# A change to a kernel

A Trainium2 kernel in Tile for eight cores. Each change is traced through the code before it is run; then its result is given, and at the end why.

## The inputs

From the reference program:

~~~python
kernel_name = 'mk_adaln_d1_jaxref_r4_151434'
_drawn_inputs = setup_float32
def setup_float32(seed: int=0):
    np.random.seed(seed)
    _w = jnp.asarray
    def _L0_attn_setup():
        import jax, jax.numpy as jnp
        import numpy as np
        import math
        B, S, DIM, HEADS = (2, 512, 256, 16)
        def _alibi_slopes(n_heads):
            def pow2_slopes(n):
                start = 2 ** (-2 ** (-(math.log2(n) - 3)))
                return [start * start ** i for i in range(n)]
            if math.log2(n_heads).is_integer():
                slopes = pow2_slopes(n_heads)
            else:
                closest = 2 ** math.floor(math.log2(n_heads))
                slopes = pow2_slopes(closest)
                slopes += pow2_slopes(2 * closest)[0::2][:n_heads - closest]
            return np.asarray(slopes, dtype=np.float32).reshape(n_heads, 1, 1)
        key = jax.random.key(0)
        k1, k2, k3 = jax.random.split(key, 3)
        x = jax.random.normal(k1, (B, S, DIM), dtype=jnp.float32)
        W_qkv = jax.random.normal(k2, (3 * DIM, DIM), dtype=jnp.float32) * 0.02
        W_o = jax.random.normal(k3, (DIM, DIM), dtype=jnp.float32) * 0.02
        return {'x': x, 'W_qkv': W_qkv, 'W_o': W_o}
    _L0_attn_in = _L0_attn_setup()
    def _L0_ffn_setup():
        import jax, jax.numpy as jnp
        import numpy as np
        D_MODEL = 256
        D_HIDDEN = 1024
        N_EXPERTS = 8
        B, S = (2, 512)
        key = jax.random.key(0)
        ks = jax.random.split(key, 4)
        sd = 1.0 / np.sqrt(D_MODEL)
        sh = 1.0 / np.sqrt(D_HIDDEN)
        return {'x': jax.random.normal(ks[0], (B, S, D_MODEL), dtype=jnp.float32), 'Wg': jax.random.normal(ks[1], (D_MODEL, N_EXPERTS), dtype=jnp.float32) * sd, 'bg': jnp.zeros((N_EXPERTS,), dtype=jnp.float32), 'W1': jax.random.normal(ks[2], (N_EXPERTS, D_MODEL, D_HIDDEN), dtype=jnp.float32) * sd, 'b1': jnp.zeros((N_EXPERTS, D_HIDDEN), dtype=jnp.float32), 'W2': jax.random.normal(ks[3], (N_EXPERTS, D_HIDDEN, D_MODEL), dtype=jnp.float32) * sh, 'b2': jnp.zeros((N_EXPERTS, D_MODEL), dtype=jnp.float32)}
    _L0_ffn_in = _L0_ffn_setup()
    _L0_c = _w((lambda *s: np.random.randn(*s).astype(np.float32) * 0.05)(2, 256))
    _L0_wmod = _w((lambda *s: np.random.randn(*s).astype(np.float32) * 0.05)(256, 6 * 256) * 256 ** (-0.5))
    _d = {'L0_attn_x': _L0_attn_in['x'], 'L0_attn_W_qkv': _L0_attn_in['W_qkv'], 'L0_attn_W_o': _L0_attn_in['W_o'], 'L0_ffn_Wg': _L0_ffn_in['Wg'], 'L0_ffn_bg': _L0_ffn_in['bg'], 'L0_ffn_W1': _L0_ffn_in['W1'], 'L0_ffn_b1': _L0_ffn_in['b1'], 'L0_ffn_W2': _L0_ffn_in['W2'], 'L0_ffn_b2': _L0_ffn_in['b2'], 'L0_c': _L0_c, 'L0_wmod': _L0_wmod}
    _x0 = _d['L0_attn_x']
    _d['L0_attn_x'] = jax.random.normal(jax.random.fold_in(jax.random.key(0), 1), (2, 2048, 256), dtype=_x0.dtype)
    del _x0
    return _d
def setup_float32(seed=0):
    import zlib
    import numpy as np
    out = dict(_drawn_inputs(seed))
    spreads = {'L0_ffn_bg': (0.0, 0.1), 'L0_ffn_b1': (0.0, 0.465), 'L0_ffn_b2': (0.0, 0.321)}
    factors = {'L0_attn_W_qkv': 3.097, 'L0_attn_W_o': 3.676}
    for name, (base, spread) in spreads.items():
        noise = np.random.default_rng([zlib.crc32(name.encode()), seed]).standard_normal(out[name].shape)
        drawn = base * np.exp(spread * noise) if base else spread * noise
        out[name] = jnp.asarray(drawn.astype(out[name].dtype))
    for name, factor in factors.items():
        out[name] = (out[name] * factor).astype(out[name].dtype)
    return out
def setup_inputs():
    return {k: jnp.asarray(v).astype(jnp.bfloat16) for k, v in setup_float32(0).items()}
~~~

## The kernel

This version passes the check below. Parts that the changes do not touch are left out, as marked.

~~~python
import numpy as np
import ml_dtypes
import concourse.bass as bass
from concourse import mybir
BF = mybir.dt.bfloat16
F32 = mybir.dt.float32
AF = mybir.ActivationFunctionType
OP = mybir.AluOpType
AX = mybir.AxisListType
ET = mybir.EngineType
NPBF = ml_dtypes.bfloat16
B, S, D, H, HD = 2, 2048, 256, 16, 16
E, HID = 8, 1024
CAP = 128
EPS = 1e-5
SLOPES = [2.0 ** (-0.5 * (h + 1)) for h in range(H)]
NB = [1, 1, 2, 2, 3, 4, 6, 8, 16, 16, 16, 16, 16, 16, 16, 16]
def input_shard_spec():
    return {
        "L0_attn_x": ("core_a", None, None),
        "L0_c": ("core_a", None),
    }
def head_units(nb):
    groups = [(j,) for j in range(8)] + [(8, 9), (10, 11), (12, 13, 14, 15)]
    units = []
    for grp in groups:
        unit, o = [], 0
        for j in grp:
            if j < nb:
                unit.append((j, o, 512 - 32 * j))
                o += 512 - 32 * j
        if unit:
            units.append(unit)
    return units
def rounds_of(t):
    banks = [(t, g, u) for g in range(4) for u in head_units(NB[4 * t + g])]
    banks.sort(key=lambda z: (z[2][0][0], z[1]))
    return [banks[i:i + 2] for i in range(0, len(banks), 2)]
def consts(nc):
    c = {}
    c["ident"] = np.eye(128, dtype=np.float32)
    c["tri"] = np.triu(np.ones((128, 128), np.float32))
    c["ones"] = np.ones((128, 128), np.float32)
    c["slots"] = np.tile(np.concatenate([2.0 ** e * (128 + np.arange(CAP)) for e in range(E)]), (128, 1))
    c["pow2"] = np.tile(2.0 ** np.arange(E), (128, 1))
    c["ramp"] = np.tile(np.arange(8, 0, -1, dtype=np.float32), (128, 1))
    c["blk8"] = np.array([[float(p // 16 == h) for h in range(8)] for p in range(128)], np.float32)
    pos = np.arange(S, dtype=np.float64)
    bias = np.zeros((4, 4, 2, S), np.float32)
    for t in range(4):
        for g in range(4):
            v = (-np.float32(SLOPES[4 * t + g]) * pos).astype(np.float32)
            hi = v.astype(NPBF).astype(np.float32)
            lo = (v - hi).astype(NPBF).astype(np.float32)
            for part, val in enumerate((hi, lo)):
                bias[t, g, part] = val
    c["blk"] = np.array([[float(p // 32 == g and p % 32 < 16) for g in range(4)] for p in range(128)], np.float32)
    c["eye32"] = np.tile(np.eye(32, dtype=np.float32), (4, 1))
    order = ["ident", "eye32", "tri", "ones", "pow2", "ramp", "blk", "blk8", "slots"]
    offs, o = {}, 0
    for n in order:
        offs[n] = (o, c[n].shape[1])
        o += c[n].shape[1]
    big = np.concatenate([c[n] for n in order], 1).astype(NPBF)
    p = np.arange(128)[None, :]
    i = np.arange(128)[:, None] % 32
    mask = np.stack([np.where(p > 4 * i + r, -30000.0, 0.0) for r in range(4)]).astype(np.float32)
    colv = np.zeros((128, 1), np.float32)
    for g in range(4):
        colv[32 * g + 16] = 1.0
        colv[32 * g + 17] = 1.0
    pos = np.arange(128)
    mk = np.array([[float(j >= NB[h]) for h in range(8)] for j in range(16)], np.float32).reshape(1, 128).repeat(128, 0)
    mq = np.stack([np.stack([(128 * u + pos >= 32 * NB[h]) for h in range(8)], 1) for u in range(4)], 1)
    mq = mq.astype(np.float32).reshape(128, 32)
    lim = np.zeros((128, 16), np.float32)
    for h in range(8):
        lim[:, h] = -SLOPES[h] * 128 * NB[h] - np.log1p(-np.exp(-SLOPES[h])) + np.log(2.0 ** 14) + 0.5
    lim[:, 8:12] = [1e25, -1e-34, CAP + 0.5, 1.0]
    f = np.concatenate([np.eye(128, dtype=np.float32), colv, lim, mk, mq], 1)
    k = np.arange(512)[None, :]
    maskx = np.stack([np.where(k > 4 * pos[:, None] + r, -1e30, 0.0) for r in range(4)]).astype(np.float32)
    return (nc.inline_tensor(maskx.astype(NPBF), "cmaskx"), nc.inline_tensor(big, "cbig"), offs, nc.inline_tensor(bias.astype(NPBF), "cbias"),
            nc.inline_tensor(mask.astype(NPBF), "cmask"), nc.inline_tensor(f, "cf32"))
def kernel(tc, ins, outs):
    nc = tc.nc
    x, Wqkv, Wo = ins["L0_attn_x"], ins["L0_attn_W_qkv"], ins["L0_attn_W_o"]
    Wg, bg, W1, b1 = ins["L0_ffn_Wg"], ins["L0_ffn_bg"], ins["L0_ffn_W1"], ins["L0_ffn_b1"]
    W2, b2, cc_, wmod = ins["L0_ffn_W2"], ins["L0_ffn_b2"], ins["L0_c"], ins["L0_wmod"]
    out = outs[0]
    maskx_d, cbig_d, offs, cbias_d, cmask_d, cf_d = consts(nc)
    with tc.sbuf_pool(name="w", bufs=1) as wp, tc.sbuf_pool(name="tmp", bufs=3) as tp, \
            tc.sbuf_pool(name="pp", bufs=6) as pp, tc.psum_pool(name="ps", bufs=1) as ps, \
            tc.tile_pool(name="dr", bufs=1, space=bass.MemoryType.DRAM) as dr:
        def sb(shape, dt, name, tag=None):
            return wp.tile(shape, dt, name=name, tag=tag or name)
        def big():
            return ps.tile([128, 2, 512], F32, name="S", tag="S", bufs=3)
        def bigb():
            return ps.tile([128, 2, 512], BF, name="Sb", tag="S", bufs=3)
        def small():
            return ps.tile([128, 512], F32, name="O", tag="O", bufs=1)
        def accum():
            return ps.tile([128, 512], F32, name="A", tag="A", bufs=1)
        pid = nc.sync.partition_id()
        r = pid % 4
        cT = sb([128, 2], BF, "cT")
        cbig = sb([128, cbig_d.shape[1]], BF, "cbig")
        cf = sb([128, cf_d.shape[1]], F32, "cf")
        maskt = sb([128, 128], BF, "maskt")
        xq = sb([128, 4, D], BF, "xq")
        xk = [sb([128, 4, D], BF, f"xk{c}") for c in range(4)]
        wqn = sb([128, 6, D], BF, "wqn")
        wm = sb([128, 2, 6 * D], BF, "wm")
        won = sb([128, 2, D], BF, "won")
        w1 = sb([128, E, 2, HID], BF, "w1")
        w2 = sb([128, E, 8, D], BF, "w2")
        wg = sb([128, 2, E], BF, "wg")
        bgr = sb([1, E], BF, "bgr")
        b1n = sb([64, 128], BF, "b1n")
        b2b = sb([128, E, D], BF, "b2b")
        KT = [sb([128, S], BF, f"KT{t}") for t in range(4)]
        KW = [128 * max(NB[4 * t:4 * t + 4]) for t in range(4)]
        for t in range(4):
            (nc.vector if t < 2 else nc.gpsimd).memset(KT[t][:, 0:KW[t]], 0.0)
        xv = x[0].rearrange("(t p r) d -> p t r d", r=4, p=128)
        xkv = x[0].rearrange("(t p) d -> p t d", p=128)
        nc.scalar.dma_start(out=xk[0][:], in_=xkv[:, 0:4, :])
        nc.scalar.dma_start(out=cT[:], in_=cc_[0].rearrange("(k p) -> p k", p=128), allow_slow_non_contiguous=True)
        nc.scalar.dma_start(out=cbig[:, 0:160], in_=cbig_d[:, 0:160])
        nc.sync.dma_start(out=xq[:].unsqueeze(2), in_=xv[:, :, bass.ds(r, 1), :])
        nc.scalar.dma_start(out=wm[:, :, 0:512], in_=wmod.rearrange("(k p) n -> p k n", p=128)[:, :, 0:512])
        nc.scalar.dma_start(out=cf[:], in_=cf_d[:, :])
        nc.sync.dma_start(out=wqn[:], in_=Wqkv.rearrange("(b p) d -> p b d", p=128))
        nc.sync.dma_start(out=cbig[:, 160:], in_=cbig_d[:, 160:])
        for t in range(2):
            for g in range(4):
                nc.sync.dma_start(out=KT[t][32 * g + 16:32 * g + 18, 0:KW[t]], in_=cbias_d[t, g, :, 0:KW[t]])
        nc.sync.dma_start(out=maskt[:].unsqueeze(1), in_=cmask_d.rearrange("m p i -> p m i")[:, bass.ds(r, 1), :])
        for c in range(1, 4):
            nc.sync.dma_start(out=xk[c][:], in_=xkv[:, 4 * c:4 * c + 4, :])
        nc.sync.dma_start(out=wm[:, :, 512:], in_=wmod.rearrange("(k p) n -> p k n", p=128)[:, :, 512:])
        for t in range(2, 4):
            for g in range(4):
                nc.sync.dma_start(out=KT[t][32 * g + 16:32 * g + 18, 0:KW[t]], in_=cbias_d[t, g, :, 0:KW[t]])
        nc.sync.dma_start(out=won[:], in_=Wo.rearrange("(b p) d -> p b d", p=128))
        nc.sync.dma_start(out=wg[:], in_=Wg.rearrange("(k p) e -> p k e", p=128))
        nc.sync.dma_start(out=bgr[:], in_=bg[:].unsqueeze(0))
        nc.sync.dma_start(out=b1n[:], in_=b1.rearrange("e (c p) -> (e c) p", p=128))
        nc.sync.dma_start(out=b2b[:], in_=b2[:, :].unsqueeze(0).to_broadcast([128, E, D]))
        for e in range(E):
            nc.sync.dma_start(out=w1[:, e], in_=W1[e].rearrange("(k p) h -> p k h", p=128))
            nc.sync.dma_start(out=w2[:, e], in_=W2[e].rearrange("(c p) d -> p c d", p=128))
        def cst(n):
            o, w = offs[n]
            return cbig[:, o:o + w]
        ident, tri, ones, slots = cst("ident"), cst("tri"), cst("ones"), cst("slots")
        ramp, pow2, blk, blk8 = cst("ramp"), cst("pow2"), cst("blk"), cst("blk8")
        eye32 = cst("eye32")
        identf, colv = cf[:, 0:128], cf[:, 128:129]
        wqkT = sb([128, 2, 8, 128], BF, "wqkT")
        wvT = sb([128, 2, D], BF, "wvT")
        negh = sb([128, 8], F32, "negh")
        hTq = sb([128, 2, 512], BF, "hTq")
        hTa = sb([128, 4, 2, 512], BF, "hTa")
        hT = [hTa[:, c] for c in range(4)]
        QT = [sb([128, 512], BF, f"QT{t}") for t in range(4)]
        Va = sb([128, 4, 4, H, 32], BF, "Va")
        V = [Va[:, c] for c in range(4)]
        OnT = sb([128, 4, 512], BF, "OnT")
        th = sb([128, 2], F32, "th")
        sil = sb([128, 2], F32, "sil")
        sparts = sb([128, 2, 3], BF, "sparts")
        res = sb([128, 2], F32, "res")
        modT = sb([128, 12], F32, "modT")
        gaT = sb([128, 2], F32, "gaT")
        sbT, cbT = modT[:, 6:8], modT[:, 8:10]
        gb = sb([128, D], F32, "gb")
        spb = sb([128, 2, 3, 128], BF, "spb")
        wop = sb([128, 2, 4, 4, 32], BF, "wop")
        woT = sb([128, 4, D + 3 * E], BF, "woT")
        w3 = sb([128, 2, 3, E], BF, "w3")
        w2f = sb([128, 4, E], F32, "w2f")
        xqT = sb([128, 2, 512], BF, "xqT")
        wk8 = sb([128, 2, 128], BF, "wk8")
        cs = sb([128, E], F32, "cs")
        nm = sb([128, 160], F32, "nm")
        wgf = sb([128, 2, E], F32, "wgf")
        wgm = sb([128, 2, E], F32, "wgm")
        sb3 = sb([128, 2, 3], BF, "sb3")
        sbB = sb([128, 2, 3, 128], BF, "sbB")
        lgb = sb([128, E], F32, "lgb")
        b1T = sb([128, 64], F32, "b1T")
        def mod_cols(lo, hi):
            pm = small()
            for n in range(lo, hi):
                for k in range(2):
                    nc.tensor.matmul(pm[:, 3 * n:3 * n + 3], wm[:, k, 128 * n:128 * n + 128], sparts[:, k, :],
                                     start=(k == 0), stop=(k == 1))
            nc.vector.tensor_reduce(modT[:, lo:hi], pm[:, 3 * lo:3 * hi].rearrange("p (n t) -> p n t", t=3), AX.X, OP.add)
        def gate(dst, src, shape, nm):
            sg = tp.tile(shape, F32, name="sg" + nm, tag="yt" if nm == "b" else "sga", bufs=2)
            nc.vector.tensor_scalar(sg[:], src, 0.0, 2.0, OP.is_ge, OP.mult)
            ab = tp.tile(shape, F32, name="ab" + nm, tag="yt" if nm == "b" else "aba", bufs=2)
            cp = tp.tile(shape, F32, name="cp" + nm, bufs=1)
            nc.vector.tensor_copy(cp[:], src)
            nc.vector.scalar_tensor_tensor(ab[:], cp[:], -1.0, cp[:], OP.mult, OP.max)
            nc.vector.tensor_scalar(ab[:], ab[:], 0.25, None, OP.max)
            nc.vector.scalar_tensor_tensor(dst, sg[:], -1.0, ab[:], OP.add, OP.mult)
        def ln_stats(src, nt, nm):
            st = tp.tile([128, nt, 6], F32, name="st" + nm, bufs=4 if nm == "2" else 3)
            mv = tp.tile([128, nt, 2], F32, name="mv" + nm, bufs=4 if nm == "2" else 3)
            for t in range(nt):
                nc.vector.bn_stats(st[:, t, :], src[:, t, :])
            for t in range(nt):
                nc.vector.bn_aggr(mv[:, t, :], st[:, t, :])
            return mv, nt, nm
        def ln_rs(mv, nt, nm):
            ve = tp.tile([128, nt], F32, name="ve" + nm, bufs=4 if nm == "2" else 3)
            nc.vector.tensor_scalar(ve[:], mv[:, :, 1], EPS, None, OP.add)
            rs = tp.tile([128, nt], F32, name="rs" + nm, bufs=4 if nm == "2" else 3)
            nc.gpsimd.tensor_tensor(rs[:], ve[:], negh[:, 0:nt], OP.pow)
            return mv, rs, nt, nm
        def ln_nb(mv, rs, nt, nm):
            nb_ = tp.tile([128, nt], F32, name="nb" + nm, bufs=4 if nm == "2" else 3)
            nc.vector.scalar_tensor_tensor(nb_[:], mv[:, :, 0], -1.0, rs[:], OP.mult, OP.mult)
            return rs, nb_
        def ln_fin(*a):
            return ln_nb(*ln_rs(*a))
        def ln_norm(src, rs, nb_, engs):
            xn = tp.tile([128, 4, D], BF, name="xn", bufs=3)
            for t in range(4):
                engs[t].tensor_scalar(xn[:, t, :], src[:, t, :], rs[:, t:t + 1], nb_[:, t:t + 1], OP.mult, OP.add)
            return xn
        def ln_T(xn, dst, pts=None):
            if pts is None:
                pt = ps.tile([128, 2, 512], BF, name="pt", tag="O", bufs=1)
                halves = [pt[:, 0, :], pt[:, 1, :]]
            else:
                halves = [p[:] for p in pts]
            for dh in range(2):
                for t in range(4):
                    nc.tensor.transpose(halves[dh][:, 128 * t:128 * t + 128], xn[:, t, 128 * dh:128 * dh + 128], ident)
            for dh in range(2):
                if pts is not None and dh == 0:
                    nc.scalar.activation(dst[:, dh, :], halves[dh], AF.Identity, bias=modT[:, dh:dh + 1], scale=modT[:, 2 + dh:3 + dh])
                else:
                    nc.vector.tensor_scalar(dst[:, dh, :], halves[dh], modT[:, 2 + dh:3 + dh], modT[:, dh:dh + 1], OP.mult, OP.add)
        def q_proj(t, pq=None, act=False):
            pq = pq or small()[:]
            for dh in range(2):
                nc.tensor.matmul(pq, wqkT[:, dh, t, :], hTq[:, dh, :], start=(dh == 0), stop=(dh == 1))
            if act:
                nc.scalar.activation(QT[t][:], pq, AF.Identity, bias=colv, scale=HD ** -0.5)
            else:
                nc.vector.tensor_scalar(QT[t][:], pq, HD ** -0.5, colv, OP.mult, OP.add)
        def k_proj(t, c, pk=None, full=False):
            w = 512 if full else min(512, KW[t] - 512 * c)
            if w <= 0:
                return
            pk = pk or small()[:]
            for dh in range(2):
                nc.tensor.matmul(pk[:, 0:w], wqkT[:, dh, 4 + t, :], hT[c][:, dh, 0:w], start=(dh == 0), stop=(dh == 1))
            cs = slice(512 * c, 512 * c + w)
            nc.vector.tensor_tensor(KT[t][:, cs], pk[:, 0:w], KT[t][:, cs], OP.add)
        def v_proj(c, half):
            pv = small()
            for uu in range(2):
                u = 2 * half + uu
                for dh in range(2):
                    nc.tensor.matmul(pv[:, 256 * uu:256 * uu + 256], hT[c][:, dh, 128 * u:128 * u + 128],
                                     wvT[:, dh, :], start=(dh == 0), stop=(dh == 1))
            nc.vector.tensor_copy(V[c][:, 2 * half:2 * half + 2, :, 0:16].rearrange("p u h c -> p (u h) c"),
                                  pv[:].rearrange("p (h c) -> p h c", c=16))
        rounds = [rd for t in range(4) for rd in rounds_of(t)]
        S_, P_, acc_, den_, norms = {}, {}, {}, {}, []
        left = {t: sum(NB[4 * t:4 * t + 4]) for t in range(4)}
        leftq = {q: 16 for q in range(4)}
        rmax, rmin = sb([128, 4], F32, "rmax"), sb([128, 4], F32, "rmin")
        due, step = [[] for _ in range(80)], [0]
        seen = {(t, g): 0 for t in range(4) for g in range(4)}
        def qk(n):
            rd = rounds[n]
            S_[n] = sp = big()
            for i in range(4):
                for a, (t, g, u) in enumerate(rd):
                    if i < len(u):
                        j, o, w = u[i]
                        nc.tensor.matmul(sp[:, a, o:o + w], KT[t][32 * g:32 * g + 32, 128 * j:128 * j + 128],
                                         QT[t][32 * g:32 * g + 32, 32 * j:512], start=True, stop=False)
                for a, (t, g, u) in enumerate(rd):
                    if i < len(u):
                        o = u[i][1]
                        nc.tensor.matmul(sp[:, a, o:o + 32], maskt[32 * g:32 * g + 32, :], eye32[32 * g:32 * g + 32, :],
                                         start=False, stop=True)
            P_[n] = P = pp.tile([128, 2, 512], BF, name="P")
            fill = [u[-1][1] + u[-1][2] for _, _, u in rd]
# ... lines 298 to 302 left out
        def pv(ns):
            todo = []
            for i in range(4):
                for n in ns:
                    for a, (t, g, u) in enumerate(rounds[n]):
                        if i < len(u):
                            todo.append((n, a, t, g, u[i]))
            todo.sort(key=lambda z: z[2])
            for n, a, t, g, (j, o, w) in todo:
# ... lines 312 to 326 left out
        def compact(t, src):
            da = dr.tile([4, 512], F32, name=f"da{t}")
            cd = sb([128, 16], F32, f"cd{t}")
            nc.sync.dma_start(out=da[:], in_=src.rearrange("(g c) q -> g c q", c=32)[:, 16, :])
            nc.sync.dma_start(out=cd[:], in_=da[:].rearrange("g (a k) -> (g a) k", k=16))
            return cd
        def extremes(t, cd):
            nc.vector.tensor_reduce(rmax[:, t:t + 1], cd[:], AX.X, OP.max)
            nc.vector.tensor_reduce(rmin[:, t:t + 1], cd[:], AX.X, OP.min)
        def norm_start(t, src):
            cd = compact(t, src[:])
            if t < 2:
                due[max(step[0] + 2, 14 + 4 * t)].append(lambda: norm_mid(t, src, cd))
                return
            for q in range(4):
                due[step[0] + 1 + q].append(lambda q=q: norm_q(t, src, q))
            due[step[0] + 5].append(lambda: (nc.vector.reciprocal(cd[:], cd[:]), extremes(t, cd)))
        def norm_q(t, src, q):
            qs = slice(128 * q, 128 * q + 128)
            dq = tp.tile([128, 128], F32, name="dq", bufs=2)
            nc.vector.stream_shuffle(dq[:], src[:, qs], [16] * 32)
            nc.vector.reciprocal(dq[:], dq[:])
            nc.gpsimd.tensor_tensor(OnT[:, t, qs], src[:, qs], dq[:], OP.mult)
        def norm_mid(t, src, cd):
            nc.vector.reciprocal(cd[:], cd[:])
            extremes(t, cd)
            db = dr.tile([4, 512], F32, name=f"db{t}")
            bd = tp.tile([128, 512], F32, name="bd", bufs=1)
            nc.sync.dma_start(out=db[:].rearrange("g (a k) -> (g a) k", k=16), in_=cd[:])
            for g in range(4):
                nc.sync.dma_start(out=bd[32 * g:32 * g + 32, :], in_=db[g:g + 1, :].to_broadcast([32, 512]))
            due[step[0] + 4].append(lambda: nc.gpsimd.tensor_tensor(OnT[:, t, :], src[:], bd[:], OP.mult))
        def quarter(q):
            cs = slice(128 * q, 128 * q + 128)
# ... lines 361 to 363 left out
            aq = tp.tile([128, 128], F32, name="aq", bufs=2)
            nc.vector.tensor_copy(aq[:], acc_[3][:, cs])
            def rest():
                nc.vector.stream_shuffle(dq, aq[:], [16] * 32)
                nc.vector.reciprocal(dq, dq)
                nc.vector.tensor_tensor(OnT[:, 3, cs], aq[:], dq, OP.mult)
            norms.append(rest)
            if q == 0:
                due[step[0] + 3].append(lambda: run(route_a(0, small())))
                for later in (4, 5, 6):
                    due[step[0] + later].append(lambda: [next(chains[0], None) for _ in range(3)])
        def prep_ga():
            mod_cols(4, 6)
            gate(gaT[:], modT[:, 4:6], [128, 2], "a")
            for n in range(2):
                nc.vector.tensor_scalar(wop[:, n, :, :, 0:16].rearrange("p t g c -> p (t g) c"),
                                        won[:, n, :].rearrange("p (h c) -> p h c", c=16), gaT[:, n:n + 1], None, OP.mult)
        def prep_wo(half):
            pwo = ps.tile([128, 512], BF, name="pwo", tag="O", bufs=1)
            for tt in range(2):
                for n in range(2):
                    nc.tensor.transpose(pwo[:, 256 * tt + 128 * n:256 * tt + 128 * n + 128],
                                        wop[:, n, 2 * half + tt].rearrange("p g c -> p (g c)"), ident)
            nc.vector.tensor_copy(woT[:, 2 * half:2 * half + 2, 0:D], pwo[:].rearrange("p (t n) -> p t n", n=D))
        def prep_b():
            mod_cols(6, 10)
            nc.vector.tensor_scalar(modT[:, 8:10], modT[:, 8:10], 1.0, None, OP.add)
            nc.gpsimd.tensor_copy(wgf[:], wg[:])
            for k in range(2):
                nc.gpsimd.tensor_scalar(wgm[:, k, :], wgf[:, k, :], cbT[:, k:k + 1], None, OP.mult)
            split3([w3[:, :, i, :] for i in range(3)], wgm[:], [128, 2, E], "w")
            split3([sb3[:, :, i] for i in range(3)], sbT, [128, 2], "s")
            nc.gpsimd.tensor_copy(sbB[:], sb3[:].unsqueeze(3).to_broadcast([128, 2, 3, 128]))
        def split3(parts, src, shape, nm_):
            rest = tp.tile(shape, F32, name="sp" + nm_, bufs=1)
            nc.gpsimd.tensor_copy(parts[0], src)
            nc.gpsimd.tensor_tensor(rest[:], src, parts[0], OP.subtract)
            nc.gpsimd.tensor_copy(parts[1], rest[:])
            nc.gpsimd.tensor_tensor(rest[:], rest[:], parts[1], OP.subtract)
            nc.gpsimd.tensor_copy(parts[2], rest[:])
        def prep_lgb():
            plb = small()
            for k in range(2):
                for i in range(3):
                    nc.tensor.matmul(plb[:, 0:E], sbB[:, k, i, :], wg[:, k, :], start=(k + i == 0), stop=False)
            nc.tensor.matmul(plb[:, 0:E], ones[0:1, :], bgr[:], start=False, stop=True)
            for k in range(2):
                nc.tensor.matmul(plb[:, E:4 * E], ones, w3[:, k].rearrange("p i e -> p (i e)"), start=(k == 0), stop=(k == 1))
            nc.vector.tensor_copy(lgb[:], plb[:, 0:E])
            nc.vector.tensor_reduce(cs[:], plb[:, E:4 * E].rearrange("p (i e) -> p e i", e=E), AX.X, OP.add)
        def prep_w2():
            pw2_ = small()
            for t in range(4):
                for n in range(2):
                    nc.tensor.matmul(pw2_[:, 24 * t:24 * t + 24], wop[:, n, t].rearrange("p g c -> p (g c)"),
                                     w3[:, n].rearrange("p i e -> p (i e)"), start=(n == 0), stop=(n == 1))
            nc.vector.tensor_reduce(w2f[:], pw2_[:, 0:96].rearrange("p (t i e) -> p t e i", t=4, e=E), AX.X, OP.add)
            split3([woT[:, :, D + E * i:D + E * i + E] for i in range(3)], w2f[:], [128, 4, E], "o")
        def prep_xqT():
            px = ps.tile([128, 2, 512], BF, name="px", tag="O", bufs=1)
            for n in range(2):
                for u in range(4):
                    nc.tensor.transpose(px[:, n, 128 * u:128 * u + 128], xq[:, u, 128 * n:128 * n + 128], ident)
            nc.vector.tensor_copy(xqT[:], px[:])
        def prep_sq(t):
            sqs[t] = KT[2][:, 512 * t:512 * t + 512]
            nc.gpsimd.tensor_tensor(sqs[t], QT[t][:], QT[t][:], OP.mult)
        def prep_b1():
            pb1 = ps.tile([128, 64], BF, name="pb1", tag="O", bufs=1)
            nc.tensor.transpose(pb1[:], b1n[:], ident[0:64, 0:64])
            nc.vector.tensor_copy(b1T[:], pb1[:])
        def prep_gb():
            pgb = small()
            for k in range(2):
                for q in range(3):
                    nc.tensor.matmul(pgb[:, 0:256], spb[:, k, q, :], wm[:, k, 1280:1536], start=(k + q == 0), stop=(k + q == 3))
            gate(gb[:], pgb[:, 0:256], [128, D], "b")
        xn, st_, sqs = {}, {}, {}
        def task_T(c):
            return lambda: ln_T(xn[c], hT[c])
        def task_k(t, c):
            return lambda: k_proj(t, c)
        def task_v(c):
            return lambda: (v_proj(c, 0), v_proj(c, 1))
        def task_s(c):
            def run():
                mv = ln_stats(xk[c], 4, "k")
                xn[c] = ln_rs(*mv)
            return run
        def task_sh(c, half):
            def run():
                if half == 0:
                    st_[c] = (tp.tile([128, 4, 6], F32, name="stk"), tp.tile([128, 4, 2], F32, name="mvk"))
                st, mv = st_[c]
                for t in (2 * half, 2 * half + 1):
                    nc.vector.bn_stats(st[:, t, :], xk[c][:, t, :])
                for t in (2 * half, 2 * half + 1):
                    nc.vector.bn_aggr(mv[:, t, :], st[:, t, :])
                if half:
                    xn[c] = ln_rs(mv, 4, "k")
            return run
        def task_n(c):
            def run():
                mv, rs, _, _ = xn[c]
                mr = tp.tile([128, 4], F32, name="mr")
                nc.gpsimd.tensor_scalar(mr[:], mv[:, :, 0], -1.0, None, OP.mult)
                nc.gpsimd.tensor_tensor(mr[:], mr[:], rs[:], OP.mult)
                xn[c] = tp.tile([128, 4, D], BF, name="xn", bufs=3)
                for t in range(4):
                    nc.gpsimd.tensor_scalar(xn[c][:, t, :], xk[c][:, t, :], rs[:, t:t + 1], mr[:, t:t + 1], OP.mult, OP.add)
            return run
        def v(c, h):
            return lambda: v_proj(c, h)
        def q(t):
            return lambda: q_proj(t)
# ... lines 479 to 490 left out
        code = sb([128, 4], F32, "code")
        Pd = {}
        PT = [sb([128, E, 128], BF, f"PT{u}", f"xk{u}") for u in range(4)]
        ln2 = {}
        def route_a(u, pa, on=None):
            on, us = on or OnT, slice(128 * u, 128 * u + 128)
            for t in range(4):
                nc.tensor.matmul(pa[:, 0:D + 24], on[:, t, us], woT[:, t, :], start=(t == 0), stop=False)
            for n in range(2):
                nc.tensor.matmul(pa[:, D:D + 24], xqT[:, n, us], w3[:, n].rearrange("p i e -> p (i e)"), start=False, stop=False)
            nc.tensor.matmul(pa[:, 0:D], ident, xq[:, u, :], start=False, stop=True)
            yield
            nc.scalar.copy(x1[:, u, :], pa[:, 0:D])
            st = tp.tile([128, 6], F32, name="st2", bufs=4)
            mv = tp.tile([128, 1, 2], F32, name="mv2", bufs=4)
            nc.vector.bn_stats(st[:], pa[:, 0:D])
            yield
            nc.vector.bn_aggr(mv[:, 0, :], st[:])
            yield
            nc.vector.tensor_reduce(lgr[:, u, :], pa[:, D:D + 24].rearrange("p (i e) -> p e i", e=E), AX.X, OP.add)
            ln2[u] = ln_rs(mv, 1, "2")
            yield
        def run(*gens):
            gens = list(gens)
            while gens:
                gens = [g for g in gens if next(g, gens) is not gens]
        def route_b(u, eng):
# ... lines 518 to 523 left out
            cl = tp.tile([128, E], F32, name="cl", bufs=4)
# ... lines 525 to 528 left out
            mx = tp.tile([128, 2], F32, name="mx", bufs=4)
# ... lines 530 to 539 left out
        def route_c(u, pp_):
            for v_ in range(u + 1):
                nc.tensor.matmul(pp_[:, 0:E], tri if v_ == u else ones, ohb[:, v_, :], start=(v_ == 0), stop=(v_ == u))
            ct = tp.tile([128, E], F32, name="ct", bufs=2)
            nc.vector.scalar_tensor_tensor(ct[:], pp_[:, 0:E], 127.0, ohp[:, u, :], OP.add, OP.mult)
            nc.vector.tensor_reduce(code[:, u:u + 1], ct[:], AX.X, OP.add)
            flat = KT[u // 2][:, E * CAP * (u % 2):E * CAP * (u % 2 + 1)]
            Pd[u] = flat.rearrange("p (e s) -> p e s", s=CAP)
            nc.vector.tensor_scalar(flat, slots, code[:, u:u + 1], None, OP.is_equal)
        def undispatch(u, ppt):
            for e in range(E):
                nc.tensor.transpose(ppt[:, e, :], Pd[u][:, e, :], ident)
            nc.scalar.copy(PT[u][:], ppt[:])
# ... lines 553 to 555 left out
        with tc.manual_schedule(engines={ET.PE, ET.Activation, ET.DVE, ET.Pool}):
# ... lines 557 to 575 left out
            def warmup(n):
                for _ in range(n):
                    nc.tensor.matmul(pwarm[:], warm[:, 0:128], warm[:], start=True, stop=True)
            def bank(tag):
                return ps.tile([128, 512], BF, name="pb" + tag, tag=tag, bufs=3 if tag == "S" else 1)
            def bankf():
                return ps.tile([128, 512], F32, name="pfS", tag="S", bufs=3)
# ... lines 583 to 624 left out
            N = len(rounds)
# ... lines 626 to 648 left out
            def key_norms(c):
                for dh in range(2):
                    nc.tensor.matmul(pk[:, c % 2, :], wk8[:, dh, :], hT[c][:, dh, :], start=(dh == 0), stop=(dh == 1))
                sqk[c] = pp.tile([128, 512], BF, name="sqk", tag="P")
                nc.scalar.activation(sqk[c][:], pk[:, c % 2, :], AF.Square)
            def gather_x(u):
                for dh in range(2):
                    for half in range(2):
                        nc.tensor.matmul(pd[dh][:, half, :], xn2b[:, u, 128 * dh:128 * dh + 128],
                                         Pd[u][:, 4 * half:4 * half + 4, :].rearrange("p e s -> p (e s)"), start=(u == 0), stop=(u == 3))
# ... lines 659 to 665 left out
            key_norms(1)
            key_norms(2)
            key_norms(3)
            run(route_b(1, nc.gpsimd), route_b(2, nc.scalar), route_b(3, nc.scalar))
            for u in range(4):
                route_c(u, accum() if u % 2 == 0 else small())
                if u > 0:
                    gather_x(u - 1)
            gather_x(3)
            cd3 = compact(3, den_[3][:])
            for half in range(2):
                hs = slice(512 * half, 512 * half + 512)
                nc.vector.tensor_scalar(xs[0][:, hs], pd[0][:, half, :], cbT[:, 0:1], sbT[:, 0:1], OP.mult, OP.add)
                nc.scalar.activation(xs[1][:, hs], pd[1][:, half, :], AF.Identity, bias=sbT[:, 1:2], scale=cbT[:, 1:2])
        flips = [0]
        order = list("OA")
        def flip(shape=(128, 512), dt=F32):
            flips[0] += 1
            n = order[flips[0] % len(order)]
            return ps.tile(list(shape), dt, name=n + "f", tag=n, bufs=3 if n == "S" else 1)
        def verdict():
            st3 = sb([128, 3], F32, "st3")
            extremes(3, cd3)
            nc.vector.tensor_reduce(st3[:, 0:1], rmax[:], AX.X, OP.max)
            nc.vector.tensor_reduce(st3[:, 1:2], rmin[:], AX.X, OP.min)
            nc.vector.tensor_scalar(st3[:, 1:2], st3[:, 1:2], -1.0, None, OP.mult)
            cnt = flip()
            for u in range(4):
                nc.tensor.matmul(cnt[:, 0:E], ones, ohb[:, u, :], start=(u == 0), stop=(u == 3))
            nc.vector.tensor_reduce(st3[:, 2:3], cnt[:, 0:E], AX.X, OP.max)
            pck = big()
            nc.tensor.matmul(pck[0:16, 0, 0:128], n16[:], identf, start=True, stop=True)
            for i in range(3):
                nc.tensor.matmul(pck[0:1, 1, 128 * i:128 * i + 128], st3[:, i:i + 1], identf, start=True, stop=True)
            mx16 = sb([16, 1], F32, "mx16")
            nc.vector.tensor_reduce(mx16[:], pck[0:16, 0, 0:128], AX.X, OP.max)
            vals = sb([1, 4], F32, "vals")
            nc.vector.tensor_reduce(vals[:, 0:3], pck[0:1, 1, 0:384].rearrange("p (i q) -> p i q", q=128), AX.X, OP.max)
            pck2 = flip()
            nc.tensor.matmul(pck2[0:1, 0:16], mx16[:], identf[0:16, 0:16], start=True, stop=True)
            ub = sb([1, 24], F32, "ub")
            nc.vector.tensor_copy(ub[:, 0:16], pck2[0:1, 0:16])
            nc.vector.tensor_tensor(ub[:, 0:8], ub[:, 0:8], ub[:, 8:16], OP.mult)
            half_ = sb([1, 8], F32, "half_")
            nc.gpsimd.memset(half_[:], 0.5)
            nc.gpsimd.tensor_tensor(ub[:, 16:24], ub[:, 0:8], half_[:], OP.pow)
            nc.vector.tensor_tensor(ub[:, 16:24], ub[:, 16:24], lim[0:1, 0:8], OP.add)
            gmax = sb([1, 2], F32, "gmax")
            nc.vector.tensor_reduce(gmax[:, 0:1], ub[:, 16:24], AX.X, OP.max)
            nc.vector.tensor_scalar(gmax[:, 0:1], gmax[:, 0:1], 80.0, None, OP.min)
            eul = sb([1, 1], F32, "eul")
            nc.gpsimd.memset(eul[:], float(np.e))
            nc.gpsimd.tensor_tensor(gmax[:, 1:2], eul[:], gmax[:, 0:1], OP.pow)
            nc.vector.tensor_tensor(vals[:, 3:4], gmax[:, 1:2], vals[:, 0:1], OP.mult)
            nc.vector.tensor_tensor(vals[:], vals[:], lim[0:1, 8:12], OP.is_gt)
            flag = sb([1, 1], mybir.dt.int32, "flag")
            nc.vector.tensor_reduce(gmax[:, 0:1], vals[:], AX.X, OP.max)
            nc.vector.tensor_copy(flag[:], gmax[:, 0:1])
            return flag
        n16 = sb([128, 16], F32, "n16")
        def norms_max():
            pn = flip()
            for c in range(4):
                for u in range(4):
                    nc.tensor.matmul(pn[:, 32 * c + 8 * u:32 * c + 8 * u + 8], sqk[c][:, 128 * u:128 * u + 128], blk8, start=True, stop=True)
            for t in range(2):
                for u in range(4):
                    o = 128 + 8 * u + 4 * t
                    nc.tensor.matmul(pn[:, o:o + 4], sqs[t][:, 128 * u:128 * u + 128], blk, start=True, stop=True)
            nc.vector.tensor_tensor(nm[:], pn[:, 0:160], cf[:, 145:305], OP.mult)
            nc.vector.tensor_reduce(n16[:, 0:8], nm[:, 0:128].rearrange("p (j h) -> p h j", h=8), AX.X, OP.max)
            nc.vector.tensor_reduce(n16[:, 8:16], nm[:, 128:160].rearrange("p (u h) -> p h u", h=8), AX.X, OP.max)
        ys = sb([128, E, D], BF, "ys", "OnT")
        for e in range(E):
            ph = big()
            for c in range(8):
                for dh in range(2):
                    nc.tensor.matmul(ph[:, c // 4, 128 * (c % 4):128 * (c % 4) + 128], w1[:, e, dh, 128 * c:128 * c + 128],
                                     xs[dh][:, CAP * e:CAP * e + CAP], start=(dh == 0), stop=(dh == 1))
            hb = tp.tile([128, 8, CAP], F32, name="hb", bufs=2)
            nc.vector.tensor_tensor(hb[:], ph[:].rearrange("p a (c s) -> p (a c) s", s=CAP),
                                    b1T[:, 8 * e:8 * e + 8].unsqueeze(2).to_broadcast([128, 8, CAP]), OP.add)
            gl = tp.tile([128, 8, CAP], BF, name="gl", bufs=2)
            nc.scalar.activation(gl[:], hb[:], AF.Gelu)
            py = flip()
            for c in range(8):
                nc.tensor.matmul(py[:, 0:D], gl[:, c, :], w2[:, e, c, :], start=(c == 0), stop=(c == 7))
            nc.vector.tensor_tensor(ys[:, e, :], py[:, 0:D], b2b[:, e, :], OP.add)
            if e == 0:
                norms_max()
                undispatch(0, flip([128, E, 128], BF))
                undispatch(1, flip([128, E, 128], BF))
            if e == 1:
                undispatch(2, flip([128, E, 128], BF))
                undispatch(3, flip([128, E, 128], BF))
            if e == 2:
                prep_gb()
            if e == 2:
                flag = verdict()
        def exact():
            mf = tp.tile([128, 512], BF, name="mf", tag="xn", bufs=3)
            nc.sync.dma_start(out=mf[:].unsqueeze(1), in_=maskx_d.rearrange("m p i -> p m i")[:, bass.ds(r, 1), :])
            for t in range(4):
                nc.vector.memset(KT[t][:], 0.0)
                for g in range(4):
                    nc.sync.dma_start(out=KT[t][32 * g + 16:32 * g + 18, :], in_=cbias_d[t, g])
                for c in range(4):
                    k_proj(t, c, flip()[:], True)
            onx = tp.tile([128, 4, 512], BF, name="onx", tag="hb", bufs=2)
            for u in range(4):
                ot = pp.tile([128, H, 32], BF, name="ot", tag="P")
                po = ps.tile([128, H, 32], F32, name="po", tag="A", bufs=1)
                for h in range(H):
                    t, g = h // 4, h % 4
                    banks = [big() for _ in range(u // 2 + 1)]
                    wid = [min(2, u + 1 - 2 * b_) for b_ in range(u // 2 + 1)]
                    mc = tp.tile([128, 3], F32, name="mc", bufs=2)
                    ng = tp.tile([128, 1], F32, name="ng", bufs=2)
                    for c in range(u + 1):
                        nc.tensor.matmul(banks[c // 2][:, c % 2, :], QT[t][32 * g:32 * g + 32, 128 * u:128 * u + 128],
                                         KT[t][32 * g:32 * g + 32, 512 * c:512 * c + 512], start=True, stop=(c < u))
                    nc.tensor.matmul(banks[u // 2][:, u % 2, :], ident, mf[:], start=False, stop=True)
                    for b_, w in enumerate(wid):
                        nc.vector.tensor_reduce(mc[:, b_:b_ + 1], banks[b_][:, 0:w, :].rearrange("p a n -> p (a n)"), AX.X, OP.max)
                    if len(wid) == 2:
                        nc.vector.tensor_reduce(mc[:, 2:3], mc[:, 0:2], AX.X, OP.max)
                    top = 2 if len(wid) == 2 else 0
                    nc.gpsimd.tensor_scalar(ng[:], mc[:, top:top + 1], -1.0, None, OP.mult)
                    for b_, w in enumerate(wid):
                        pe = pp.tile([128, 2, 512], BF, name="pe", tag="P")
                        nc.scalar.activation(pe[:, 0:w, :], banks[b_][:, 0:w, :], AF.Exp, bias=ng[:])
                        pt = ps.tile([128, 8, 128], BF, name="ptx", tag="O", bufs=1)
                        for jj in range(4 * w):
                            nc.tensor.transpose(pt[:, jj, :], pe[:, jj // 4, 128 * (jj % 4):128 * (jj % 4) + 128], ident)
                        ptb = pp.tile([128, 8, 128], BF, name="ptb", tag="P")
                        nc.scalar.copy(ptb[:, 0:4 * w], pt[:, 0:4 * w])
                        for jj in range(4 * w):
                            j = 8 * b_ + jj
                            nc.tensor.matmul(po[:, h, :], ptb[:, jj, :], V[j // 4][:, j % 4, h, :], start=(j == 0), stop=(j == 4 * u + 3))
                rd = tp.tile([128, H], F32, name="rd", bufs=2)
                nc.vector.reciprocal(rd[:], po[:, :, 16])
                nc.vector.tensor_tensor(ot[:], po[:], rd[:].unsqueeze(2).to_broadcast([128, H, 32]), OP.mult)
                for t in range(4):
                    pt = ps.tile([128, 4, 128], BF, name="ptx", tag="O", bufs=1)
                    nc.tensor.transpose(pt[:, 0, :], ot[:, 4 * t:4 * t + 4, :].rearrange("p g c -> p (g c)"), ident)
                    nc.vector.tensor_copy(onx[:, t, 128 * u:128 * u + 128], pt[:, 0, :])
            for u in range(4):
                run(route_a(u, flip(), onx))
                run(route_b(u, nc.vector))
            hx = pp.tile([128, 2, 512], BF, name="hx", tag="P")
            for dh in range(2):
                pt = ps.tile([128, 4, 128], BF, name="ptx", tag="O", bufs=1)
                for u in range(4):
                    nc.tensor.transpose(pt[:, u, :], xn2b[:, u, 128 * dh:128 * dh + 128], ident)
                nc.vector.tensor_scalar(hx[:, dh, :], pt[:].rearrange("p u q -> p (u q)"), cbT[:, dh:dh + 1], sbT[:, dh:dh + 1], OP.mult, OP.add)
            nc.vector.tensor_copy(oh[:], ohb[:])
            acc = tp.tile([128, 4, D], F32, name="accx", tag="hb", bufs=2)
            nc.vector.memset(acc[:], 0.0)
            for e in range(E):
                gx = hTa[:].rearrange("p c d n -> p (c d) n")
                for c in range(8):
                    ph = flip()
                    for dh in range(2):
                        nc.tensor.matmul(ph[:], w1[:, e, dh, 128 * c:128 * c + 128], hx[:, dh, :], start=(dh == 0), stop=(dh == 1))
                    nc.scalar.activation(gx[:, c, :], ph[:], AF.Gelu, bias=b1T[:, 8 * e + c:8 * e + c + 1])
                for u in range(4):
                    py = flip()
                    for c in range(8):
                        nc.tensor.matmul(py[:, 0:D], gx[:, c, 128 * u:128 * u + 128], w2[:, e, c, :], start=(c == 0), stop=(c == 7))
                    yb = tp.tile([128, D], F32, name="yt", bufs=2)
                    nc.vector.tensor_tensor(yb[:], py[:, 0:D], b2b[:, e, :], OP.add)
                    nc.vector.scalar_tensor_tensor(acc[:, u, :], yb[:], oh[:, u, e:e + 1], acc[:, u, :], OP.mult, OP.add)
            for u in range(4):
                nc.vector.tensor_tensor(acc[:, u, :], acc[:, u, :], gb[:], OP.mult)
                nc.vector.tensor_tensor(x1[:, u, :], x1[:, u, :], acc[:, u, :], OP.add)
                nc.vector.memset(PT[u][:], 0.0)
            nc.vector.memset(ys[:], 0.0)
        unsafe = nc.values_load(flag[0:1, 0:1], min_val=0, max_val=1)
        with tc.If(unsafe > 0):
            exact()
        fin = sb([128, 4, D], BF, "fin", "hTq")
        for u in range(4):
            pc = flip()
            for e in range(E):
                nc.tensor.matmul(pc[:, 0:D], PT[u][:, e, :], ys[:, e, :], start=(e == 0), stop=(e == E - 1))
            yt = tp.tile([128, D], F32, name="yt", bufs=2)
            nc.vector.tensor_tensor(yt[:], pc[:, 0:D], gb[:], OP.mult)
            nc.vector.tensor_tensor(fin[:, u, :], yt[:], x1[:, u, :], OP.add)
        every = [sb([128, 8, D], BF, f"every{u}", f"KT{u}") for u in range(4)]
        with tc.collective(replica_groups=[list(range(8))], shared_outs=[e[:] for e in every], sems=4) as col:
            def send(u):
                return col.remote_dma_broadcast_einops(every[u][:], fin[:, u, :], remote_sem=col.sems[u], repeat="R p d -> S p R d")
            inc = [send(0), send(1)]
            for u in range(4):
                col.wait_inc(col.sems[u], inc[u], acquire=[every[u][:]])
                if u < 2:
                    inc.append(send(u + 2))
        for u in range(4):
            for b_ in range(2):
                nc.sync.dma_start(out=out[b_, 512 * u:512 * u + 512, :].rearrange("(p r) d -> p r d", r=4),
                                  in_=every[u][:, 4 * b_:4 * b_ + 4, :])
~~~

## The check

Each version is built for the chip and then run in the instruction-level simulator with its race detector on. The run must end, and the outputs must be finite and agree with the reference within bounds. A version can fail by a data race, a semaphore race, a deadlock, NaN or inf, wrong values, a read of memory that it has not written, or a refusal by the build. The simulator fills memory that was never written with NaN and refuses most reads of bytes that still belong to an earlier tile. Tile gives a tile its slot at its first write; tiles of one tag take their slots in the order in which the code first writes them, while other ready work may be reordered; a deadlock over slots is found when the kernel is built.

## Change 1, to the kernel above

~~~diff
--- before.py
+++ after.py
@@ -2,6 +2,7 @@
 import ml_dtypes
 import concourse.bass as bass
 from concourse import mybir
+from concourse.libnrt import PhysicalAddress, get_dma_mask_from_physical, logical_to_physical_core_id
 BF = mybir.dt.bfloat16
 F32 = mybir.dt.float32
 AF = mybir.ActivationFunctionType
@@ -853,13 +854,19 @@
             nc.vector.tensor_tensor(fin[:, u, :], yt[:], x1[:, u, :], OP.add)
         every = [sb([128, 8, D], BF, f"every{u}", f"KT{u}") for u in range(4)]
         with tc.collective(replica_groups=[list(range(8))], shared_outs=[e[:] for e in every], sems=4) as col:
-            def send(u):
-                return col.remote_dma_broadcast_einops(every[u][:], fin[:, u, :], remote_sem=col.sems[u], repeat="R p d -> S p R d")
-            inc = [send(0), send(1)]
-            for u in range(4):
-                col.wait_inc(col.sems[u], inc[u], acquire=[every[u][:]])
-                if u < 2:
-                    inc.append(send(u + 2))
+            for arm in tc.SwitchCoreId([ET.Pool]):
+                rank = arm.logical % 8
+                root = logical_to_physical_core_id(arm.logical - rank, arm.node_id_4, trn_type="TRN2")
+                masks = [get_dma_mask_from_physical(
+                    logical_to_physical_core_id(arm.logical - rank + k_, arm.node_id_4, trn_type="TRN2"), root) for k_ in range(8)]
+                to = PhysicalAddress.from_phys(root, node_id=arm.node_id_4)
+                assert to.rid == arm.pa.rid
+                for u in range(4):
+                    col.remote_dma(every[u][:, rank, :], fin[:, u, :], remote_sem=col.sems[u], pid=to.pnc, routing_id=to.rid,
+                                   dma_engine_mask=masks[rank])
+                if rank == 0:
+                    for u in range(4):
+                        col.wait_inc(col.sems[u], sum(bin(m_).count("1") for m_ in masks), acquire=[every[u][:]])
         for u in range(4):
             for b_ in range(2):
                 nc.sync.dma_start(out=out[b_, 512 * u:512 * u + 512, :].rearrange("(p r) d -> p r d", r=4),
~~~

### Trace

1. The diff, hunk by hunk.
- The import hunk adds `PhysicalAddress`, `get_dma_mask_from_physical` and `logical_to_physical_core_id`. It touches no memory.
- The collective hunk removes `send(u)` (a broadcast of `fin[:, u, :]` with `repeat="R p d -> S p R d"`), the list `inc`, and four `wait_inc` calls that every core ran. It adds a loop over arms for the Pool engine. Each arm sends four slices of `fin` to `every[u][:, rank, :]` on one core, called `root`. Only the arm with `rank == 0` waits, on `col.sems[0..3]`.
- Tags touched: `KT0..KT3` (by `every`) and `hTq` (by `fin`). Shapes and the number of semaphores are unchanged, and no PSUM bank is used. The output loop that reads `every[u]` is unchanged.

2. Who is the destination in each arm? `rank = arm.logical % 8`, and `root` is the physical core of `arm.logical - rank`. With logical cores 0..7:
- first arm: rank 0, logical 0 - 0 = 0;
- middle arm: rank 3, 3 - 3 = 0;
- last arm: rank 7, 7 - 7 = 0.

All eight arms give `pid=to.pnc` of logical core 0. No arm names any other core. The old call had an R axis for the source and an S axis for the destination, so all eight cores received all eight slices. The destination set has shrunk from eight cores to one.

3. Are the shapes legal? `every[u]` is `[128, 8, 256]` BF, so `every[u][:, rank, :]` is `[128, 256]`, and `fin[:, u, :]` is `[128, 256]` BF. They match, with no cast. Per partition a slice is 512 bytes at offset 512*rank. The last one ends at 512*8 = 4096 bytes, exactly the size of `KT` (2048 elements of 2 bytes). The access stays inside the tile.

4. Do two senders overlap at the root? Rank 0 writes bytes 0..511, rank 3 bytes 1536..2047, rank 7 bytes 3584..4095, for each u in a separate tile. The eight slices are disjoint and cover all of `every[u]` on core 0. Root's data is complete once all have landed.

5. Does the root's wait count agree with the increments? For each u, sender k uses `dma_engine_mask=masks[k]`, and the wait value is the sum of the set bits of all eight masks. `masks` is built from the same logical base in every arm, so root's `masks[k]` equals the one that sender k uses. If each engine of a mask posts +1, the sum is the full count. The Trainium skill says that participating engines each post a strongly ordered +1 after their data, and that only the full count means that all of it landed. That account is for local DMAs; for a masked remote DMA it does not say. Semaphores are one per u, each waited on once at its total, so different u cannot fill one another's count. No short count is visible.

6. Which waits went with the removed block? On every core, `col.wait_inc(col.sems[u], inc[u], acquire=[every[u][:]])` ran for u = 0, 1, 2, 3. It ordered the local reads of `every[u]` after the arrivals and acquired the tile. It also held `send(2)` behind the wait for u = 0 and `send(3)` behind the one for u = 1. Now all four sends are issued at once. Their sources are four different slices of `fin`, and their destinations are four different tiles, so the throttle was not needed for data. On ranks 1 to 7 no wait is left at all.

7. Can a remote write land in root's `KT` bytes while root still reads `Pd` or `sqs` there? `every` takes tags `KT0..KT3`. `shared_outs=[e[:] for e in every]` is still given to `tc.collective` and all eight cores stay in `replica_groups`, so the ready signals of the collective, which peers wait for, are still declared for those tiles. Nothing in the diff takes them away. No fault follows from the printed lines.

8. Can anything hang? Root waits for eight senders per u, and each arm, root's own included, issues all four sends before any `wait_inc`. No sender waits for root's data. The semaphore totals are reachable, so no cycle shows.

9. What do ranks 1 to 7 read in the output loop? The lines are outside the arm loop and outside any test of rank:
`nc.sync.dma_start(out=out[b_, 512 * u:512 * u + 512, :]...,` with `in_=every[u][:, 4 * b_:4 * b_ + 4, :]`.
They run on each core. Take rank 3, u = 0, b_ = 0: the source is `every[0][:, 0:4, :]` in core 3's own SBUF. Who writes those bytes under the name `every[0]` on core 3?
- The remote sends all go to core 0 (step 2), including core 3's own send.
- There is no local copy from `fin` into `every`.
- `wait_inc` with its `acquire` runs only in the arm of rank 0.

So there is no writer. The same is true for u = 1, 2, 3 and b_ = 1, and for ranks 1, 2, 4, 5, 6 and 7.

10. What lies in those bytes? The slot carries tag `KT0`. It last held the tile `KT[0]`: keys at first, then the dispatch one-hots through `flat = KT[u // 2][:, ...]`, `Pd[0]` and `Pd[1]`. `KT[1]` held `Pd[2]` and `Pd[3]`, and `KT[2]` held `sqs`. All of this belongs to an earlier tile. The first output DMA on a non-root core therefore reads bytes that `every[0]` has never been given.

11. Could the builder catch this first? The arms are traced in one program, and the arm of rank 0 names `every[u]` as sent and acquired, so a tile with an access before the output read exists in the trace. The missing write depends on which core takes which arm, and that shows when the cores run. The routing assertion `assert to.rid == arm.pa.rid` compares addresses within one node; all eight cores belong to one chip, and nothing printed makes it false.

12. Might only core 0's output count? No printed line restricts `out` to core 0, and each core still writes all of it. Even if a comparison looked at root alone, the read in step 9 still happens during the run on seven cores. If it were let through, those cores would hold one-hots and key data in `out`, which is wrong and finite.

13. Partly left out: `quarter` and `route_b`; they write neither `fin` nor `every` after this point, as far as the printed uses show.

14. Weighing. Root's gather adds up: disjoint slices, a full count, no cycle. The certain fault is on ranks 1 to 7, which read `every[u]` without any arrival or acquire, on every schedule. It is met at the first output DMA, before any values are compared. The expected failure is a refused read of bytes that still belong to the `KT` tiles; wrong values would follow only if that read were allowed. The remaining doubt is whether cores other than the root are held to this at all.

Verdict before the run: it reads memory that it has not written, or goes out of bounds (chance of passing: 23 in 100).

### Result

The version read memory that it had not written, or went out of bounds.

~~~text
concourse.bass_interp.WorkerFailure: Worker process crashed during simulation: 2 (exit code 1), 3 (exit code 1), 4 (exit code 1), 5 (exit code 1), 7 (exit code 1), 8 (exit code 1)
Worker 2 raised RuntimeError: Attempt to read data for sbuf tensor every0_5379 (id: 652) accessed memory that's potentially conflicting with
- KT0_128 (line 97, id: 24)
(The other workers' errors are in this exception's `raised`, and on stderr.)
~~~

## Why change 1 failed

Another version passed the same check. Against the failing version:

~~~diff
--- before.py
+++ after.py
@@ -105,6 +105,7 @@
             return ps.tile([128, 512], F32, name="A", tag="A", bufs=1)
         pid = nc.sync.partition_id()
         r = pid % 4
+        me = nc.partition_id()
         cT = sb([128, 2], BF, "cT")
         cbig = sb([128, cbig_d.shape[1]], BF, "cbig")
         cf = sb([128, cf_d.shape[1]], F32, "cf")
@@ -867,7 +868,8 @@
                 if rank == 0:
                     for u in range(4):
                         col.wait_inc(col.sems[u], sum(bin(m_).count("1") for m_ in masks), acquire=[every[u][:]])
-        for u in range(4):
-            for b_ in range(2):
-                nc.sync.dma_start(out=out[b_, 512 * u:512 * u + 512, :].rearrange("(p r) d -> p r d", r=4),
-                                  in_=every[u][:, 4 * b_:4 * b_ + 4, :])
+        with tc.If(me == 0):
+            for u in range(4):
+                for b_ in range(2):
+                    nc.sync.dma_start(out=out[b_, 512 * u:512 * u + 512, :].rearrange("(p r) d -> p r d", r=4),
+                                      in_=every[u][:, 4 * b_:4 * b_ + 4, :])
~~~

The rule, from the code and the message: an output read needs a write of `every[u]` on the core that reads it. In every arm `root` is `logical_to_physical_core_id(arm.logical - rank, ...)`, logical core 0, and `col.remote_dma(every[u][:, rank, :], ...)` goes to `pid=to.pnc`. So all eight senders fill core 0's `every[u]` and nothing fills the other seven. The output loop after the arms still runs on all cores.

`wait_inc` is by default only a declaration. It stands in the `rank == 0` arm, and the join pads the other arms' smaller count up to the largest, so on those cores the read passes its wait with no data behind it. Each output DMA for u = 0 reads 2048 of the 4096 bytes per partition in the slot tagged `KT0`, still owned by `KT[0]`: hence "sbuf tensor every0_5379 ... conflicting with KT0_128". That pair is named by the message.

In the repair, `me = nc.partition_id()` and `with tc.If(me == 0):` leave the output DMAs to the core that received data. That cures the read; no check is silenced. On a chip the unrepaired version would copy old `KT` contents (dispatch one-hots, keys) into `out` on those cores (not run). Whether those copies are consumed is not printed.

In the first kernel the broadcast filled `every[u]` on all eight cores, and every core declared its count.

The trace in hindsight. Step 9 decided it: no writer of `every[u]` on ranks 1 to 7, yet an output DMA that reads it there.

False in step 6: "It also held `send(2)` behind the wait for u = 0 and `send(3)` behind the one for u = 1". `wait_inc` executes nothing by default and holds no engine; later accesses of the buffers in `acquire=` wait.

False in step 6: "On ranks 1 to 7 no wait is left at all". The "or acquire" of step 14 repeats it, while its "without any arrival" is true. The read after the join waits for the largest count over the arms; the join pads it there, so it passes without data.

Step 13 rested on left-out lines. The result settles step 12's doubt: non-root cores' reads are checked.

To carry over. When an exchange in which all cores receive becomes a gather to one core, check every later read of the received tile: it must run only on a core on which that tile has been written, because a count padded at the join of the arms brings no data.
